# A change to a kernel

A Trainium2 kernel in Tile for eight cores. Each change is traced through the code before it is run; then its result is given, and at the end why.

## The inputs

From the reference program:

~~~python
kernel_name = 'mk_cond_seq_d1_seqx_r4_6c8ee7'
~~~

The reference program's inputs, by name, type and shape, before any split over the cores:

~~~text
x: bfloat16 [32, 256, 288]
cond_1152: bfloat16 [32, 288]
L0_cond_W_qkv: bfloat16 [288, 864]
L0_cond_b_qkv: bfloat16 [864]
L0_cond_W_proj: bfloat16 [288, 288]
L0_cond_b_proj: bfloat16 [288]
L0_cond_W_fc1: bfloat16 [288, 1152]
L0_cond_b_fc1: bfloat16 [1152]
L0_cond_W_fc2: bfloat16 [1152, 288]
L0_cond_b_fc2: bfloat16 [288]
L0_cond_W_ada: bfloat16 [288, 1728]
L0_cond_b_ada: bfloat16 [1728]
~~~

## The kernel

This version passes the check below. Parts that the changes do not touch are left out, as marked.

~~~python
from concourse import mybir
import concourse.bass as bass
from concourse.libnrt import ArmIdentity
from concourse.kernels.custom_comms.operand import get_peer_info
ET = mybir.EngineType
AF = mybir.ActivationFunctionType
ALU = mybir.AluOpType
BF = mybir.dt.bfloat16
F32 = mybir.dt.float32
NB = 4
C = 288
H = 16
D = 18
FF = 1152
NC_ARMS = 128
SHIFT = 40.0
RC_LO, RC_HI = 1e-30, 1e25
PIECES = [(0, 0, 1), (0, 1, 2), (1, 0, 2), (2, 0, 2), (3, 0, 1), (3, 1, 2)]
def input_shard_spec():
    sh = ("core_a", "core_b", "hbm")
    return {"x": (sh, None, None), "cond_1152": (sh, None)}
class Plan:
    LAT = 130
    FILL, COLD = 150, 5100.0
    def __init__(self, fill, busy=None, free=None):
        self.ops, self.fill = [], fill
        self.busy, self.free = dict(busy or {}), list(free or [0.0] * 8)
        self.cold = busy is not None and free is None
    def add(self, eng, dur, fn, deps, rank, take=(), give=()):
        self.ops.append((eng, dur, fn, [d for d in deps if d is not None], rank, take, give))
        return len(self.ops) - 1
    def place(self, take, t):
        free, used, units = self.free, set(), []
        for size in take:
            if size == 2:
                cand = [(max(free[2 * p], free[2 * p + 1]), p, (2 * p, 2 * p + 1)) for p in range(4)
                        if free[2 * p] is not None and free[2 * p + 1] is not None and 2 * p not in used]
            else:
                cand = [(free[k], -k if free[k ^ 1] is None else 8 - k, (k,)) for k in range(8)
                        if free[k] is not None and k not in used]
            if not cand:
                return None
            at, _, banks = min((max(f + self.LAT, t), o, u) for f, o, u in cand)
            t = max(t, at)
            used.update(banks)
            units.append(banks)
        return t, units
    def emit(self):
        ops, n = self.ops, len(self.ops)
# ... lines 50 to 53 left out
                users[d].append(i)
        ready = {i for i in range(n) if not left[i]}
        def start(i):
            eng, _, _, deps, _, take, _ = ops[i]
            t = busy.get(eng, 0.0)
            for d in deps:
                t = max(t, fin[d] + (self.LAT if ops[d][0] != eng else 0 if eng == "PE" else 60))
            return self.place(take, t) if take else (t, [])
        self.fin = fin
        order, done = [], 0
        while done < n:
            best = {}
            for i in ready:
                at = start(i)
                if at is not None:
                    key = (at[0], ops[i][4], i, at[1])
                    if ops[i][0] not in best or key < best[ops[i][0]]:
                        best[ops[i][0]] = key
            t, _, i, got = min(best.values())
            eng, dur, _, _, _, take, give = ops[i]
            if eng == "PE":
                t0 = busy.get(eng, 0.0)
                cold = self.cold and t < self.COLD
                idle = [(f, -k) for k, f in enumerate(free) if f is not None and f + self.LAT <= t0]
                if idle:
                    for _ in range(int((t - t0) / 213 if cold else (t - t0 - 100) / self.FILL)):
                        order.append((t0, len(order), None, -min(idle)[1]))
            done += 1
            fin[i] = busy[eng] = t + dur
            ready.discard(i)
            units[i] = got
# ... lines 85 to 95 left out
        for _, _, i, bank in sorted(order, key=lambda o: o[:2]):
# ... lines 97 to 103 left out
def kernel(tc, ins, outs):
    nc = tc.nc
    x, cond = ins["x"], ins["cond_1152"]
    wqkv_d, bqkv_d = ins["L0_cond_W_qkv"], ins["L0_cond_b_qkv"]
    wproj_d, bproj_d = ins["L0_cond_W_proj"], ins["L0_cond_b_proj"]
    wfc1_d, bfc1_d = ins["L0_cond_W_fc1"], ins["L0_cond_b_fc1"]
# ... lines 110 to 113 left out
    PSUM = bass.MemoryType.PSUM
    with (
        tc.tile_pool(name="const", bufs=1) as cp,
        tc.tile_pool(name="work", bufs=2) as wp,
        tc.tile_pool(name="small", bufs=6) as sp,
        tc.tile_pool(name="dram", bufs=1, space=bass.MemoryType.DRAM) as dp,
        tc.tile_pool(name="psum", bufs=1, space=PSUM) as pp,
    ):
        PS = pp.tile([128, 8, 512], F32, name="PS")
        PB = PS[:].bitcast(BF)
        cin = cp.tile([4, C], BF, name="cin")
        xt = [cp.tile([128, 2, C], BF, name=f"xt{b}") for b in range(NB)]
        wada = cp.tile([97, 3, 6 * C], BF, name="wada")
        wqkv = cp.tile([96, 3, 3 * C], BF, name="wqkv")
        wpad = cp.tile([96, 3, 2, H, 32], BF, name="wpad")
        wproj = cp.tile([97, 3, C], BF, name="wproj")
        wfc1 = cp.tile([128, 3, FF], BF, name="wfc1")
        wfc2 = cp.tile([128, 9, C], BF, name="wfc2")
        brow = cp.tile([1, 2 * C], BF, name="brow")
        browp = cp.tile([1, 2, H, 32], BF, name="browp")
        qkb = cp.tile([128, 4, 2, 1], F32, name="qkb")
        bvb = cp.tile([128, C], BF, name="bvb")
        bf1b = cp.tile([128, 9], BF, name="bf1b")
        bf1 = cp.tile([128, 9], F32, name="bf1")
        bf2 = cp.tile([128, C], BF, name="bf2")
        gb2 = cp.tile([128, NB, C], BF, name="gb2")
        warm = cp.tile([128, 256], BF, name="warm")
        ident = cp.tile([128, 128], BF, name="ident")
        mhalf = cp.tile([128, 2, 1], F32, name="mhalf")
        one = cp.tile([128, 1], F32, name="one")
        oneb = cp.tile([1, 1], BF, name="oneb")
        csT = cp.tile([97, 3, 4], BF, name="csT")
        aone = cp.tile([128, 2, 3, 4], F32, name="aone")
        adaT = cp.tile([128, 4, 3, 4], F32, name="adaT")
        grow = cp.tile([4, 2, C], BF, name="grow")
        gdram = dp.tile([4, 2, C], BF, name="gdram")
        gbc = cp.tile([128, NB, 2, C], BF, name="gbc")
        wpj = cp.tile([97, NB, 3, C], BF, name="wpj")
        hT = [cp.tile([96, 3, 256], BF, name=f"hT{b}") for b in range(NB)]
        h2T = [cp.tile([128, 3, 512], BF, name=f"h2T{p}") for p in range(2)]
        oT = [cp.tile([97, 3, 256], BF, name=f"oT{b}") for b in range(NB)]
        vt = [cp.tile([128, 2, H, D + 1], BF, name=f"vt{b}") for b in range(NB)]
        x2 = [cp.tile([128, 2, C], BF, name=f"x2{b}") for b in range(NB)]
        x2g = [cp.tile([128, 2, C], BF, name=f"x2g{b}") for b in range(NB)]
        mine = [cp.tile([128, 2, C], BF, name=f"mine{b}") for b in range(NB)]
        rcall = cp.tile([128, NB, 2, H, 1], F32, name="rcall")
        every = [cp.tile([128, 7, j1 - j0, C], BF, name=f"every{b}_{j0}") for b, j0, j1 in PIECES]
        q0, q1 = nc.sync, nc.scalar
        def rows(w, p):
            return w.rearrange("(k p) n -> p k n", p=p)
        def load_split(dst, w):
            q0.dma_start(out=dst[:, 0:2, :], in_=rows(w[0:256, :], 128))
            for i in range(4):
                q0.dma_start(out=dst[32 * i:32 * i + 32, 2, :], in_=w[256:288, :])
        q1.dma_start(out=cin[:], in_=cond[:, :])
        q1.dma_start(out=brow[0:1, 0:2 * C], in_=bqkv_d[None, 0:2 * C])
        q0.dma_start(out=xt[0][:], in_=x[0].rearrange("(p j) c -> p j c", j=2))
        q0.dma_start(out=wada[0:96, :, 0:2 * C], in_=rows(wada_d, 96)[:, :, 0:2 * C])
        q0.dma_start(out=wada[96:97, 2, :], in_=bada_d[None, :])
        q0.dma_start(out=wqkv[:], in_=rows(wqkv_d, 96))
        q0.dma_start(out=bvb[:], in_=bqkv_d[2 * C:3 * C].partition_broadcast(128))
        for b in range(1, NB):
            q0.dma_start(out=xt[b][:], in_=x[b].rearrange("(p j) c -> p j c", j=2))
        q0.dma_start(out=wada[0:96, :, 2 * C:6 * C], in_=rows(wada_d, 96)[:, :, 2 * C:6 * C])
        q0.dma_start(out=wproj[0:96, :, :], in_=rows(wproj_d, 96))
        q0.dma_start(out=wproj[96:97, 2, :], in_=bproj_d[None, :])
        q0.dma_start(out=bf2[:], in_=bfc2_d[:].partition_broadcast(128))
        load_split(wfc1, wfc1_d)
        q0.dma_start(out=bf1b[:], in_=bfc1_d.rearrange("(f p) -> p f", p=128))
        q0.dma_start(out=wfc2[:], in_=rows(wfc2_d, 128))
        nc.vector.memset(warm[:], 0.0)
# ... lines 185 to 197 left out
        def kk(k):
            return 97 if k == 2 else 96
# ... lines 200 to 203 left out
        ):
            def fill(bank):
                nc.tensor.matmul(PS[:, bank, 0:256], warm[:, 0:128], warm[:, 0:256], start=True, stop=True)
            def f32(bank, *shape, p=128):
                n = 1
                for k in shape:
                    n *= k
                v = PS[0:p, bank, 0:n]
                if len(shape) == 2:
                    return v.rearrange("p (a b) -> p a b", a=shape[0])
                if len(shape) == 3:
                    return v.rearrange("p (a b c) -> p a b c", a=shape[0], b=shape[1])
                return v
            def b16(bank, a, b, p=128):
                return PB[0:p, bank, 0:a * b].rearrange("p (a b) -> p a b", a=a)
            plan = Plan(fill, {"PE": 700.0})
            def on(eng, dur, fn, deps, rank, take=(), give=()):
                return plan.add(eng, dur, fn, deps, rank, take, give)
            def arrival(t):
                return on(f"dma{t}", t, None, [], 0)
            def ada_pair(slot, v, deps, rank):
                h = {}
                if slot:
                    spans = [(0, 128, 0, 0), (0, 128, 1, 128)] + [(32 * i, 32, 2, 256) for i in range(4)]
                else:
                    spans = [(0, 96, i, 96 * i) for i in range(3)]
                top = 128 if slot else 96
                def mm(banks):
                    h["ps"] = f32(banks[0], 2, 3, 4)
                    for s in range(2):
                        for p0, m, ck, col in spans:
                            for k in range(3):
                                c0 = (v + s) * C + col
                                nc.tensor.matmul(h["ps"][p0:p0 + m, s, ck], wada[0:kk(k), k, c0:c0 + m],
                                                 csT[0:kk(k), k, :], start=k == 0, stop=k == 2)
                a = on("PE", 1000 if slot else 500, mm, deps, rank, [1])
                return on("DVE", 110, lambda: nc.vector.tensor_tensor(
                    adaT[0:top, slot:slot + 2], h["ps"][0:top], aone[0:top], op=ALU.add), [a], rank, give=[(a, 0)])
            def cond_chain(rank):
                h = {}
                def tr(banks):
                    h["ps"] = b16(banks[0], 3, 4, p=96)
                    for k in range(3):
                        nc.tensor.transpose(h["ps"][:, k, :], cin[:, k * 96:(k + 1) * 96], ident[0:4, 0:4])
                def th():
                    h["th"] = sp.tile([96, 3, 4], F32, name="th")
                    nc.scalar.activation(h["th"][:], h["ps"], AF.Tanh, scale=0.5)
                def half():
                    h["half"] = sp.tile([96, 3, 4], F32, name="half")
                    nc.vector.tensor_scalar(h["half"][:], h["ps"], 0.5, None, op0=ALU.mult)
                a = on("PE", 80, tr, [arrival(3600)], rank, [1])
                b = on("ACT", 100, th, [a], rank)
                c = on("DVE", 80, half, [a], rank)
                return on("DVE", 80, lambda: nc.vector.scalar_tensor_tensor(
                    csT[0:96, :, :], h["th"][:], 1.0, h["half"][:], op0=ALU.add, op1=ALU.mult),
                    [b, c], rank, give=[(a, 0)])
            def gates(deps, rank):
                ends = []
                for gi, v in ((0, 2), (1, 5)):
                    h = {}
                    def mm(banks, h=h, v=v):
                        h["ps"] = f32(banks[0], C, p=4)
                        for k in range(3):
                            nc.tensor.matmul(h["ps"], csT[0:kk(k), k, :], wada[0:kk(k), k, v * C:(v + 1) * C],
                                             start=k == 0, stop=k == 2)
                    a = on("PE", 450, mm, deps, rank, [1])
                    ends.append(on("DVE", 365, lambda h=h, gi=gi: nc.vector.tensor_copy(grow[:, gi, :], h["ps"]),
                                   [a], rank, give=[(a, 0)]))
# ... lines 272 to 275 left out
                return on("SP", 5500, bounce, ends, rank)
            def fold(b, deps, rank):
                def f(k):
                    nc.gpsimd.tensor_tensor(wpj[0:kk(k), b, k, :], wproj[0:kk(k), k, :],
                                            gbc[0:kk(k), b, 0, :], op=ALU.mult)
                ops = [on("Pool", 690, lambda k=k: f(k), deps, rank) for k in range(3)]
                on("DVE", 220, lambda: nc.vector.tensor_tensor(gb2[:, b], bf2[:], gbc[:, b, 1, :], op=ALU.mult),
                   deps, b + 3.2)
                return ops
            def stats(h, src, j):
                if j == 0:
                    h["mv"] = sp.tile([128, 2, 2], F32, name="mv")
                    h["st"] = sp.tile([128, 2, 6], F32, name="st")
                nc.vector.bn_stats(h["st"][:, j], src[:, j, :])
                if j == 1:
                    for i in range(2):
                        nc.vector.bn_aggr(h["mv"][:, i], h["st"][:, i])
            def rstd(h):
                h["rs"] = sp.tile([128, 2, 1], F32, name="rs")
                nc.gpsimd.tensor_scalar(h["rs"][:], h["mv"][:, :, 1:2], 1e-6, None, op0=ALU.add)
                nc.gpsimd.tensor_tensor(h["rs"][:], h["rs"][:], mhalf[:], op=ALU.pow)
            def normalize(h, src, on_dve, wide):
                xn = h["xn"] = wp.tile([128, 2, 384], BF, name="xn", bufs=6)
                if not on_dve:
                    nm = sp.tile([128, 2, 1], F32, name="nm")
                    nc.gpsimd.tensor_tensor(nm[:], h["mv"][:, :, 0:1], h["rs"][:], op=ALU.mult)
                    nc.gpsimd.tensor_scalar(nm[:], nm[:], -1.0, None, op0=ALU.mult)
                for j in range(2):
                    if wide:
                        parts = [(xn[:, j, 0:256], src[:, j, 0:256]),
                                 (xn[:, j, 256:384].rearrange("p (r c) -> p r c", r=4),
                                  src[:, j, None, 256:288].to_broadcast([128, 4, 32]))]
                    else:
                        parts = [(xn[:, j, 0:C], src[:, j])]
                    for o, i in parts:
                        if on_dve:
                            nc.vector.tensor_scalar(o, i, h["mv"][:, j, 0:1], h["rs"][:, j],
                                                    op0=ALU.subtract, op1=ALU.mult)
                        else:
                            nc.gpsimd.tensor_scalar(o, i, h["rs"][:, j], nm[:, j], op0=ALU.mult, op1=ALU.add)
            def turn(h, s_sh, bank):
                w = h["w"] = 128 if s_sh else 96
                tp = h["tp"] = b16(bank, 3, 256, p=w)
                for j in range(2):
                    for k in range(3):
                        nc.tensor.transpose(tp[:, k, j * 128:(j + 1) * 128], h["xn"][:, j, k * w:(k + 1) * w], ident[:])
            def modulate(h, dst, k, b, s_sh, eng):
                sh, sc = adaT[0:h["w"], s_sh, k, b:b + 1], adaT[0:h["w"], s_sh + 1, k, b:b + 1]
                if eng == "ACT":
                    nc.scalar.activation(dst[:, k], h["tp"][:, k], AF.Identity, bias=sh, scale=sc)
                else:
                    nc.vector.tensor_scalar(dst[:, k], h["tp"][:, k], sc, sh, op0=ALU.mult, op1=ALU.add)
            def norm_ops(src, deps, rank, on_dve, wide):
                h = {}
                a = on("DVE", 370, lambda: stats(h, src, 0), deps[:1] if wide else deps, rank)
                a = on("DVE", 530, lambda: stats(h, src, 1), [a] + deps, rank)
                a = on("Pool", 850, lambda: rstd(h), [a], rank)
                if on_dve:
                    a = on("DVE", 930 if wide else 560, lambda: normalize(h, src, True, wide), [a], rank)
                else:
                    a = on("Pool", 2000 if wide else 1600, lambda: normalize(h, src, False, wide), [a], rank)
                return h, a
            def turn_ops(h, dst, b, s_sh, deps, ada, rank, engs):
                a = on("PE", 400, lambda banks: turn(h, s_sh, banks[0]), deps, rank, [1])
                return [on(e, 320 if e == "DVE" else 450, lambda k=k, e=e: modulate(h, dst, k, b, s_sh, e),
                           [a, ada], rank, give=[(a, 0)] if k == 2 else ())
                        for k, e in enumerate(engs)]
            def h2view(b):
                return h2T[b // 2][:, :, (b % 2) * 256:(b % 2) * 256 + 256]
            def windows(src):
                return bass.AP(src.tensor, src.offset, [list(src.ap[0]), [C, 2], [D, 8], [1, D]])
            def pad_ops(k, half, eng, deps, rank):
                def f():
                    e = nc.vector if eng == "DVE" else nc.gpsimd
                    c0 = half * 8 * D
                    e.tensor_copy(wpad[:, k, :, 8 * half:8 * half + 8, 0:D], windows(wqkv[:, k, c0:c0 + 32]))
                return on(eng, 210 if eng == "DVE" else 620, f, deps, rank)
            def bias_ops(deps, rank):
                h = {}
                def mm(banks):
                    h["ps"] = f32(banks[0], 4, 2, 1)
                    for g in range(4):
                        for s in range(2):
                            nc.tensor.matmul(h["ps"][:, g, s], browp[0:1, s, 4 * g:4 * g + 4].rearrange(
                                "p h d -> p (h d)"), oneb[:], start=True, stop=True)
                def pad():
                    src = brow[0:1, 0:32]
                    nc.gpsimd.tensor_copy(
                        browp[:, :, :, 0:D],
                        bass.AP(src.tensor, src.offset, [list(src.ap[0]), [C, 2], [D, H], [1, D]]))
                a = on("Pool", 1100, pad, deps, rank)
                a = on("PE", 250, mm, [a], rank, [1])
                return on("DVE", 75, lambda: nc.vector.tensor_copy(qkb[:], h["ps"]), [a], rank, give=[(a, 0)])
            def qk_mm(h, b, g, bank):
                h["ps"] = ps = f32(bank, 2, 256)
                for s in range(2):
                    for k in range(3):
                        nc.tensor.matmul(ps[:, s, :], wpad[:, k, s, 4 * g:4 * g + 4].rearrange("p h d -> p (h d)"),
                                         hT[b][:, k, :], start=k == 0, stop=k == 2)
            def qk_out_act(h, qk, g):
                for s in range(2):
                    nc.scalar.activation(qk[:, g, s], h["ps"][:, s], AF.Identity, bias=qkb[:, g, s])
            def qk_out(h, qk, g):
                nc.vector.tensor_tensor(qk[:, g], h["ps"], qkb[:, g].to_broadcast([128, 2, 256]), op=ALU.add)
            def v_mm(h, b, j, bank):
                h["ps"] = ps = f32(bank, C)
                for k in range(3):
                    nc.tensor.matmul(ps, hT[b][:, k, j * 128:(j + 1) * 128], wqkv[:, k, 2 * C:3 * C],
                                     start=k == 0, stop=k == 2)
            def v_out(h, b, j):
                nc.vector.tensor_tensor(
                    vt[b][:, j, :, 0:D], h["ps"].rearrange("p (h d) -> p h d", h=H),
                    bvb[:].rearrange("p (h d) -> p h d", h=H), op=ALU.add)
            def score_mm(h, qk, g, banks):
                for i in range(2):
                    h[g, i] = PS[:, banks[i]:banks[i] + 2, :].rearrange("p m (t q) -> p m t q", t=2)
                for kt in range(2):
                    for m in range(4):
                        r = 32 * m
                        nc.tensor.matmul(h[g, m // 2][:, m % 2, kt, :], qk[r:r + 32, g, 1, kt * 128:(kt + 1) * 128],
                                         qk[r:r + 32, g, 0, :], start=True, stop=True)
            def score_exp(h, pt, g, i):
                h0 = 4 * g + 2 * i
                nc.scalar.activation(pt[:, h0:h0 + 2], h[g, i], AF.Exp, bias=-SHIFT, scale=D ** -0.5)
            def pv_mm(h, b, j, pt, bank):
                ops = h[j] = f32(bank, H, D + 1)
                for hd in range(H):
# ... lines 403 to 405 left out
            def pv_out(h, b, j, osb):
                nc.vector.tensor_tensor(
                    osb[:, j, :].rearrange("p (h d) -> p h d", h=H), h[j][:, :, 0:D],
                    rcall[:, b, j].to_broadcast([128, H, D]), op=ALU.mult)
            def o_turn(h, osb, bank):
                tp = h["tp"] = b16(bank, 3, 256, p=96)
                for j in range(2):
                    for k in range(3):
                        nc.tensor.transpose(tp[:, k, j * 128:(j + 1) * 128], osb[:, j, k * 96:(k + 1) * 96], ident[:])
            def proj_mm(h, b, j, bank):
                ps = h["pj", j] = f32(bank, C)
                for k in range(3):
# ... lines 418 to 423 left out
            turns = [0]
            def next_bank():
                turns[0] = (turns[0] + 1) % 8
                return turns[0]
            def exact_batch(b):
                h = {}
                qk = wp.tile([128, 4, 2, 256], BF, name="qk")
                for g in range(4):
                    qk_mm(h, b, g, next_bank())
                    qk_out(h, qk, g)
                pt = wp.tile([128, H, 2, 256], BF, name="pt")
                for hd in range(H):
                    r, g = 32 * (hd % 4), hd // 4
                    for j in range(2):
                        ps = f32(next_bank(), 256)
                        nc.tensor.matmul(ps, qk[r:r + 32, g, 0, j * 128:(j + 1) * 128], qk[r:r + 32, g, 1, :],
                                         start=True, stop=True)
                        mx = sp.tile([128, 1], F32, name="mx")
                        nc.vector.tensor_reduce(mx[:], ps, axis=mybir.AxisListType.X, op=ALU.max)
                        nc.vector.tensor_scalar(mx[:], mx[:], -(D ** -0.5), None, op0=ALU.mult)
                        pr = wp.tile([128, 256], BF, name="pr")
                        nc.scalar.activation(pr[:], ps, AF.Exp, bias=mx[:], scale=D ** -0.5)
                        tp = b16(next_bank(), 2, 128)
                        for kt in range(2):
                            nc.tensor.transpose(tp[:, kt, :], pr[:, kt * 128:(kt + 1) * 128], ident[:])
                        nc.vector.tensor_copy(pt[:, hd, :, j * 128:(j + 1) * 128], tp)
                osb = wp.tile([128, 2, C], BF, name="osb", bufs=4)
                for j in range(2):
                    pv_mm(h, b, j, pt, next_bank())
                    nc.vector.reciprocal(rcall[:, b, j], h[j][:, :, D:D + 1])
                    pv_out(h, b, j, osb)
                o_turn(h, osb, next_bank())
                nc.vector.tensor_copy(oT[b][0:96, :, :], h["tp"])
                for j in range(2):
                    proj_mm(h, b, j, next_bank())
                    proj_out(h, b, j)
                    x2g_add(b, j)
                n = {}
                stats(n, x2[b], 0)
                stats(n, x2[b], 1)
                rstd(n)
                normalize(n, x2[b], True, True)
                return n
            gls = [wp.tile([128, 9, 512], BF, name="gl") for _ in range(2)]
            def fc1_mm(h, b0, nb, f0, banks):
                toks = h2T[b0 // 2][:, :, (b0 % 2) * 256:(b0 % 2 + nb) * 256]
                for i in range(3):
                    h[f0 + i] = f32(banks[i], 256 * nb)
                for i in range(3):
                    f = f0 + i
                    for k in range(2):
                        nc.tensor.matmul(h[f], wfc1[:, k, f * 128:(f + 1) * 128], toks[:, k, :],
                                         start=k == 0, stop=False)
                for i in range(3):
                    f = f0 + i
                    r = 32 * i
                    nc.tensor.matmul(h[f], wfc1[r:r + 32, 2, f * 128:(f + 1) * 128], toks[r:r + 32, 2, :],
                                     start=False, stop=True)
            def gelu(h, b0, nb, f):
                nc.scalar.activation(gls[b0 // 2][:, f, (b0 % 2) * 256:(b0 % 2 + nb) * 256], h[f],
                                     AF.Gelu_apprx_tanh, bias=bf1[:, f:f + 1])
            def fc1_ops(b0, nb, deps, rank, first=None):
                h, ends = {}, []
                for f0 in (0, 3, 6):
                    a = on("PE", 2080 if nb == 2 else 1150, lambda banks, f0=f0: fc1_mm(h, b0, nb, f0, banks), deps,
                           rank + f0 * .01, [1, 1, 1])
                    for i in range(3):
                        f = f0 + i
                        ends.append(on("ACT", (572 if nb == 2 else 360) + (1300 if first and f == 0 else 0),
                                       lambda f=f: gelu(h, b0, nb, f), [a] + (first or []), rank + f * .001,
                                       give=[(a, i)]))
                return ends
            def fc2_mm(h, b, j, fs, bank):
                t0 = (b % 2) * 256 + j * 128
                if bank is not None:
# ... lines 499 to 501 left out
            def fc2_out(h, b, j):
                tmp = wp.tile([128, C], BF, name="tmp")
# ... lines 504 to 533 left out
            qks = [wp.tile([128, 4, 2, 256], BF, name="qk") for _ in range(0)]
# ... lines 535 to 539 left out
            pads = [[pad_ops(k, half, "DVE" if half == 0 else "Pool", [wq], -75 + half) for k in range(3)]
                    for half in range(2)]
# ... lines 542 to 544 left out
            gate1 = [None]
            def prepare(b, after):
                if b:
                    norm[b] = norm_ops(xt[b], [arr[b], after], b - 2.2, False, False)
                else:
                    norm[0] = norm_ops(xt[0], [arr[0]], -85, True, False)
                h, a = norm[b]
                turned[b] = turn_ops(h, hT[b], b, 0, [a], ada1, b - 1.4 if b else -78,
                                     ("DVE", "ACT", "DVE") if b == 0 else ("DVE",) * 3)
            prepare(0, None)
            more = {}
            late_by = 1.6
            def attend(b):
                h = {}
                ends = []
                qkh = {}
                def qk_first(h_, g, bank):
                    if "qk" not in qkh:
                        qkh["qk"] = wp.tile([128, 4, 2, 256], BF, name="qk")
                    qk_mm(h_, b, g, bank)
                for g in range(4):
                    hh = {}
                    a = on("PE", 790, lambda banks, hh=hh, g=g: qk_first(hh, g, banks[0]), turned[b] + pads[g // 2],
                           b - 0.95 + 0.25 * g, [1])
                    act = g == 3 or (b == 0 and g == 1)
                    ends.append(on("ACT" if act else "DVE", 720 if act else 605, lambda hh=hh, g=g, act=act: (
                        qk_out_act if act else qk_out)(hh, qkh["qk"], g), [a, biased], b - 0.94 + 0.25 * g,
                        give=[(a, 0)]))
                    if b == 0 and g == 1:
                        gate1[0] = ends[0]
                vds = []
                for j in range(2):
                    hv = {}
                    a = on("PE", 450, lambda banks, hv=hv, j=j: v_mm(hv, b, j, banks[0]), turned[b] + [wq], b + 0.1, [1])
                    vds.append(on("DVE", 370, lambda hv=hv, j=j: v_out(hv, b, j), [a, ones_v[b]], b + 0.11,
                                  give=[(a, 0)]))
                exs, scores = [], []
                def ex_first(g, i):
                    if "pt" not in h:
                        h["pt"] = wp.tile([128, H, 2, 256], BF, name="pt")
                    score_exp(h, h["pt"], g, i)
                for g in range(4):
                    a = on("PE", 480, lambda banks, g=g: score_mm(h, qkh["qk"], g, banks), [ends[g]], b + g * .25 - 100, [2, 2])
                    scores.append(a)
                    for i in range(2):
                        exs.append(on("ACT", 904, lambda g=g, i=i: ex_first(g, i), [a], b + g * .25 + i * .01,
                                      give=[(a, i)]))
                oms = []
                def om_first(j):
                    if "osb" not in h:
                        h["osb"] = wp.tile([128, 2, C], BF, name="osb", bufs=4)
                    pv_out(h, b, j, h["osb"])
# ... lines 597 to 602 left out
                a = on("DVE", 465, lambda: nc.vector.tensor_copy(oT[b][0:96, :, :], h["tp"]), [a, ones_o[b]],
                       b + late_by + .01, give=[(a, 0)])
# ... lines 605 to 612 left out
            bf1c = on("DVE", 70, lambda: nc.vector.tensor_copy(bf1[:], bf1b[:]), [arrival(14000)], 0.9)
            more["fold"] = [fold(b, [gbar], b + 0.5) for b in range(NB)]
            xns2, h2d, allom = [], {}, []
            for b in range(NB):
# ... lines 617 to 619 left out
                    prepare(2, turned[1][0])
                    prepare(3, turned[2][0])
                allom += oms
                h, a = norm_ops(x2[b], ds, b + late_by + .2, b == NB - 1, True)
                xns2.append(h)
                last_norm = a
                if b < 3:
                    h2d[b] = turn_ops(h, h2view(b), b, 2, [a], ada2, b + late_by + .4, ("DVE",) * 3)
            fl = {}
            def flag_vec():
                lim = sp.tile([128, NB * 2 * H], F32, name="lim")
                fl["cnt"] = sp.tile([128, 1], F32, name="cnt")
                rcf = rcall[:].rearrange("p b j h o -> p (b j h o)")
                nc.vector.tensor_scalar(lim[:], rcf, RC_LO, RC_HI, op0=ALU.max, op1=ALU.min)
                nc.vector.scalar_tensor_tensor(lim[:], lim[:], 1.0, rcf, op0=ALU.mult, op1=ALU.not_equal,
                                               accum_out=fl["cnt"][:])
            def flag_sum(banks):
                fl["ps"] = f32(banks[0], 1, p=1)
                nc.tensor.matmul(fl["ps"], fl["cnt"][:], one[:], start=True, stop=True)
            def flag_out():
                fl["flag"] = sp.tile([1, 1], mybir.dt.int32, name="flag")
                nc.vector.tensor_copy(fl["flag"][:], fl["ps"])
# ... lines 642 to 656 left out
                turned3 = turn_ops(norms[3], h2view(3), 3, 2, [earlier(last_norm)], None, -10, ("DVE", "ACT", "DVE"))
# ... lines 658 to 684 left out
~~~

## The check

Each version is built for the chip and then run in the instruction-level simulator with its race detector on. The run must end, and the outputs must be finite and agree with the reference within bounds. A version can fail by a data race, a semaphore race, a deadlock, NaN or inf, wrong values, a read of memory that it has not written, or a refusal by the build. The simulator fills memory that was never written with NaN and refuses most reads of bytes that still belong to an earlier tile. Tile gives a tile its slot at its first write; tiles of one tag take their slots in the order in which the code first writes them, while other ready work may be reordered; a deadlock over slots is found when the kernel is built. The race detector takes semaphore waits and drains, with what follows from them, as order. Queue order serves between TensorE's matmuls and transposes, except in the row-tile case below; on another engine it does not order a compute instruction's write after an earlier compute instruction's read, whatever the distance. It also counts as data races, when nothing orders them, two engines on one PSUM bank and 32-partition quadrant, reads included; two matmuls from different row tiles of one tiling mode into one bank and quadrant; and two Pool instructions in which different Q7 cores both read or both write the same 16 partitions, the cores being counted from each operand's start partition. A wait on an engine's compute instruction covers its earlier compute instructions. Most reads of SBUF or PSUM bytes last written under another tensor's name are refused, padding included.

## Change 1, to the kernel above

~~~diff
--- before.py
+++ after.py
@@ -20,14 +20,14 @@
     sh = ("core_a", "core_b", "hbm")
     return {"x": (sh, None, None), "cond_1152": (sh, None)}
 class Plan:
-    LAT = 130
+    LAT, TURN, STAY = 130, 109, 0.15
     FILL, COLD = 150, 5100.0
     def __init__(self, fill, busy=None, free=None):
         self.ops, self.fill = [], fill
         self.busy, self.free = dict(busy or {}), list(free or [0.0] * 8)
         self.cold = busy is not None and free is None
-    def add(self, eng, dur, fn, deps, rank, take=(), give=()):
-        self.ops.append((eng, dur, fn, [d for d in deps if d is not None], rank, take, give))
+    def add(self, eng, dur, fn, deps, rank, take=(), give=(), mode="ww"):
+        self.ops.append((eng, dur, fn, [d for d in deps if d is not None], rank, take, give, mode))
         return len(self.ops) - 1
     def place(self, take, t):
         free, used, units = self.free, set(), []
@@ -54,23 +54,24 @@
                 users[d].append(i)
         ready = {i for i in range(n) if not left[i]}
         def start(i):
-            eng, _, _, deps, _, take, _ = ops[i]
+            eng, _, _, deps, _, take = ops[i][:6]
             t = busy.get(eng, 0.0)
             for d in deps:
                 t = max(t, fin[d] + (self.LAT if ops[d][0] != eng else 0 if eng == "PE" else 60))
             return self.place(take, t) if take else (t, [])
         self.fin = fin
-        order, done = [], 0
+        order, done, now = [], 0, "w"
         while done < n:
             best = {}
             for i in ready:
                 at = start(i)
                 if at is not None:
-                    key = (at[0], ops[i][4], i, at[1])
+                    turns = ops[i][0] == "PE" and ops[i][7][0] != now
+                    key = (at[0], ops[i][4] + turns * self.STAY, i, at[1])
                     if ops[i][0] not in best or key < best[ops[i][0]]:
                         best[ops[i][0]] = key
             t, _, i, got = min(best.values())
-            eng, dur, _, _, _, take, give = ops[i]
+            eng, dur, _, _, _, take, give, mode = ops[i]
             if eng == "PE":
                 t0 = busy.get(eng, 0.0)
                 cold = self.cold and t < self.COLD
@@ -78,6 +79,8 @@
                 if idle:
                     for _ in range(int((t - t0) / 213 if cold else (t - t0 - 100) / self.FILL)):
                         order.append((t0, len(order), None, -min(idle)[1]))
+                dur += (mode[0] != now) * self.TURN
+                now = mode[1]
             done += 1
             fin[i] = busy[eng] = t + dur
             ready.discard(i)
@@ -124,8 +127,8 @@
         cin = cp.tile([4, C], BF, name="cin")
         xt = [cp.tile([128, 2, C], BF, name=f"xt{b}") for b in range(NB)]
         wada = cp.tile([97, 3, 6 * C], BF, name="wada")
-        wqkv = cp.tile([96, 3, 3 * C], BF, name="wqkv")
-        wpad = cp.tile([96, 3, 2, H, 32], BF, name="wpad")
+        wqkv = cp.tile([128, 3, 3 * C], BF, name="wqkv")
+        wpad = cp.tile([128, 3, 2, H, 32], BF, name="wpad")
         wproj = cp.tile([97, 3, C], BF, name="wproj")
         wfc1 = cp.tile([128, 3, FF], BF, name="wfc1")
         wfc2 = cp.tile([128, 9, C], BF, name="wfc2")
@@ -149,7 +152,7 @@
         gdram = dp.tile([4, 2, C], BF, name="gdram")
         gbc = cp.tile([128, NB, 2, C], BF, name="gbc")
         wpj = cp.tile([97, NB, 3, C], BF, name="wpj")
-        hT = [cp.tile([96, 3, 256], BF, name=f"hT{b}") for b in range(NB)]
+        hT = [cp.tile([128, 3, 256], BF, name=f"hT{b}") for b in range(NB)]
         h2T = [cp.tile([128, 3, 512], BF, name=f"h2T{p}") for p in range(2)]
         oT = [cp.tile([97, 3, 256], BF, name=f"oT{b}") for b in range(NB)]
         vt = [cp.tile([128, 2, H, D + 1], BF, name=f"vt{b}") for b in range(NB)]
@@ -161,16 +164,16 @@
         q0, q1 = nc.sync, nc.scalar
         def rows(w, p):
             return w.rearrange("(k p) n -> p k n", p=p)
-        def load_split(dst, w):
+        def load_split(dst, w, copies):
             q0.dma_start(out=dst[:, 0:2, :], in_=rows(w[0:256, :], 128))
-            for i in range(4):
+            for i in range(copies):
                 q0.dma_start(out=dst[32 * i:32 * i + 32, 2, :], in_=w[256:288, :])
         q1.dma_start(out=cin[:], in_=cond[:, :])
         q1.dma_start(out=brow[0:1, 0:2 * C], in_=bqkv_d[None, 0:2 * C])
         q0.dma_start(out=xt[0][:], in_=x[0].rearrange("(p j) c -> p j c", j=2))
         q0.dma_start(out=wada[0:96, :, 0:2 * C], in_=rows(wada_d, 96)[:, :, 0:2 * C])
         q0.dma_start(out=wada[96:97, 2, :], in_=bada_d[None, :])
-        q0.dma_start(out=wqkv[:], in_=rows(wqkv_d, 96))
+        load_split(wqkv, wqkv_d, 2)
         q0.dma_start(out=bvb[:], in_=bqkv_d[2 * C:3 * C].partition_broadcast(128))
         for b in range(1, NB):
             q0.dma_start(out=xt[b][:], in_=x[b].rearrange("(p j) c -> p j c", j=2))
@@ -178,7 +181,7 @@
         q0.dma_start(out=wproj[0:96, :, :], in_=rows(wproj_d, 96))
         q0.dma_start(out=wproj[96:97, 2, :], in_=bproj_d[None, :])
         q0.dma_start(out=bf2[:], in_=bfc2_d[:].partition_broadcast(128))
-        load_split(wfc1, wfc1_d)
+        load_split(wfc1, wfc1_d, 4)
         q0.dma_start(out=bf1b[:], in_=bfc1_d.rearrange("(f p) -> p f", p=128))
         q0.dma_start(out=wfc2[:], in_=rows(wfc2_d, 128))
         nc.vector.memset(warm[:], 0.0)
@@ -217,17 +220,13 @@
             def b16(bank, a, b, p=128):
                 return PB[0:p, bank, 0:a * b].rearrange("p (a b) -> p a b", a=a)
             plan = Plan(fill, {"PE": 700.0})
-            def on(eng, dur, fn, deps, rank, take=(), give=()):
-                return plan.add(eng, dur, fn, deps, rank, take, give)
+            def on(eng, dur, fn, deps, rank, take=(), give=(), mode="ww"):
+                return plan.add(eng, dur, fn, deps, rank, take, give, mode)
             def arrival(t):
                 return on(f"dma{t}", t, None, [], 0)
             def ada_pair(slot, v, deps, rank):
                 h = {}
-                if slot:
-                    spans = [(0, 128, 0, 0), (0, 128, 1, 128)] + [(32 * i, 32, 2, 256) for i in range(4)]
-                else:
-                    spans = [(0, 96, i, 96 * i) for i in range(3)]
-                top = 128 if slot else 96
+                spans = [(0, 128, 0, 0), (0, 128, 1, 128)] + [(32 * i, 32, 2, 256) for i in range(4 if slot else 2)]
                 def mm(banks):
                     h["ps"] = f32(banks[0], 2, 3, 4)
                     for s in range(2):
@@ -236,9 +235,9 @@
                                 c0 = (v + s) * C + col
                                 nc.tensor.matmul(h["ps"][p0:p0 + m, s, ck], wada[0:kk(k), k, c0:c0 + m],
                                                  csT[0:kk(k), k, :], start=k == 0, stop=k == 2)
-                a = on("PE", 1000 if slot else 500, mm, deps, rank, [1])
+                a = on("PE", 1000 if slot else 660, mm, deps, rank, [1])
                 return on("DVE", 110, lambda: nc.vector.tensor_tensor(
-                    adaT[0:top, slot:slot + 2], h["ps"][0:top], aone[0:top], op=ALU.add), [a], rank, give=[(a, 0)])
+                    adaT[:, slot:slot + 2], h["ps"], aone[:], op=ALU.add), [a], rank, give=[(a, 0)])
             def cond_chain(rank):
                 h = {}
                 def tr(banks):
@@ -294,19 +293,17 @@
                 h["rs"] = sp.tile([128, 2, 1], F32, name="rs")
                 nc.gpsimd.tensor_scalar(h["rs"][:], h["mv"][:, :, 1:2], 1e-6, None, op0=ALU.add)
                 nc.gpsimd.tensor_tensor(h["rs"][:], h["rs"][:], mhalf[:], op=ALU.pow)
-            def normalize(h, src, on_dve, wide):
+            def normalize(h, src, on_dve, copies):
+                h["copies"] = copies
                 xn = h["xn"] = wp.tile([128, 2, 384], BF, name="xn", bufs=6)
                 if not on_dve:
                     nm = sp.tile([128, 2, 1], F32, name="nm")
                     nc.gpsimd.tensor_tensor(nm[:], h["mv"][:, :, 0:1], h["rs"][:], op=ALU.mult)
                     nc.gpsimd.tensor_scalar(nm[:], nm[:], -1.0, None, op0=ALU.mult)
                 for j in range(2):
-                    if wide:
-                        parts = [(xn[:, j, 0:256], src[:, j, 0:256]),
-                                 (xn[:, j, 256:384].rearrange("p (r c) -> p r c", r=4),
-                                  src[:, j, None, 256:288].to_broadcast([128, 4, 32]))]
-                    else:
-                        parts = [(xn[:, j, 0:C], src[:, j])]
+                    parts = [(xn[:, j, 0:256], src[:, j, 0:256]),
+                             (xn[:, j, 256:256 + 32 * copies].rearrange("p (r c) -> p r c", r=copies),
+                              src[:, j, None, 256:288].to_broadcast([128, copies, 32]))]
                     for o, i in parts:
                         if on_dve:
                             nc.vector.tensor_scalar(o, i, h["mv"][:, j, 0:1], h["rs"][:, j],
@@ -314,26 +311,28 @@
                         else:
                             nc.gpsimd.tensor_scalar(o, i, h["rs"][:, j], nm[:, j], op0=ALU.mult, op1=ALU.add)
             def turn(h, s_sh, bank):
-                w = h["w"] = 128 if s_sh else 96
-                tp = h["tp"] = b16(bank, 3, 256, p=w)
+                h["tp"] = b16(bank, 3, 256)
                 for j in range(2):
                     for k in range(3):
-                        nc.tensor.transpose(tp[:, k, j * 128:(j + 1) * 128], h["xn"][:, j, k * w:(k + 1) * w], ident[:])
+                        w = 32 * h["copies"] if k == 2 else 128
+                        nc.tensor.transpose(h["tp"][0:w, k, j * 128:(j + 1) * 128],
+                                            h["xn"][:, j, k * 128:k * 128 + w], ident[:])
             def modulate(h, dst, k, b, s_sh, eng):
-                sh, sc = adaT[0:h["w"], s_sh, k, b:b + 1], adaT[0:h["w"], s_sh + 1, k, b:b + 1]
+                w = 32 * h["copies"] if k == 2 else 128
+                sh, sc = adaT[0:w, s_sh, k, b:b + 1], adaT[0:w, s_sh + 1, k, b:b + 1]
                 if eng == "ACT":
-                    nc.scalar.activation(dst[:, k], h["tp"][:, k], AF.Identity, bias=sh, scale=sc)
+                    nc.scalar.activation(dst[0:w, k], h["tp"][0:w, k], AF.Identity, bias=sh, scale=sc)
                 else:
-                    nc.vector.tensor_scalar(dst[:, k], h["tp"][:, k], sc, sh, op0=ALU.mult, op1=ALU.add)
-            def norm_ops(src, deps, rank, on_dve, wide):
+                    nc.vector.tensor_scalar(dst[0:w, k], h["tp"][0:w, k], sc, sh, op0=ALU.mult, op1=ALU.add)
+            def norm_ops(src, deps, rank, on_dve, copies):
                 h = {}
-                a = on("DVE", 370, lambda: stats(h, src, 0), deps[:1] if wide else deps, rank)
+                a = on("DVE", 370, lambda: stats(h, src, 0), deps[:1] if copies == 4 else deps, rank)
                 a = on("DVE", 530, lambda: stats(h, src, 1), [a] + deps, rank)
                 a = on("Pool", 850, lambda: rstd(h), [a], rank)
                 if on_dve:
-                    a = on("DVE", 930 if wide else 560, lambda: normalize(h, src, True, wide), [a], rank)
+                    a = on("DVE", 930, lambda: normalize(h, src, True, copies), [a], rank)
                 else:
-                    a = on("Pool", 2000 if wide else 1600, lambda: normalize(h, src, False, wide), [a], rank)
+                    a = on("Pool", 2000, lambda: normalize(h, src, False, copies), [a], rank)
                 return h, a
             def turn_ops(h, dst, b, s_sh, deps, ada, rank, engs):
                 a = on("PE", 400, lambda banks: turn(h, s_sh, banks[0]), deps, rank, [1])
@@ -366,25 +365,40 @@
                 a = on("Pool", 1100, pad, deps, rank)
                 a = on("PE", 250, mm, [a], rank, [1])
                 return on("DVE", 75, lambda: nc.vector.tensor_copy(qkb[:], h["ps"]), [a], rank, give=[(a, 0)])
-            def qk_mm(h, b, g, bank):
-                h["ps"] = ps = f32(bank, 2, 256)
+            def qk_mm(h, b, g0, bank):
                 for s in range(2):
-                    for k in range(3):
-                        nc.tensor.matmul(ps[:, s, :], wpad[:, k, s, 4 * g:4 * g + 4].rearrange("p h d -> p (h d)"),
-                                         hT[b][:, k, :], start=k == 0, stop=k == 2)
+                    for i in range(2):
+                        ps, g = h[g0 + i, s] = PS[:, bank + s, 256 * i:256 * i + 256], g0 + i
+                        for k in range(2):
+                            nc.tensor.matmul(ps, wpad[:, k, s, 4 * g:4 * g + 4].rearrange("p h d -> p (h d)"),
+                                             hT[b][:, k, :], start=k == 0, stop=False)
+                for i in range(2):
+                    h[g0 + i] = PS[:, bank:bank + 2, 256 * i:256 * i + 256]
+            def qk_rest(h, b, g0):
+                for g in (g0, g0 + 1):
+                    for s in range(2):
+                        r = 32 * s
+                        nc.tensor.matmul(h[g, s][0], wpad[r:r + 32, 2, s, 4 * g:4 * g + 4].rearrange("p h d -> p (h d)"),
+                                         hT[b][r:r + 32, 2, :], start=False, stop=True)
             def qk_out_act(h, qk, g):
                 for s in range(2):
-                    nc.scalar.activation(qk[:, g, s], h["ps"][:, s], AF.Identity, bias=qkb[:, g, s])
+                    nc.scalar.activation(qk[:, g, s], h[g][:, s], AF.Identity, bias=qkb[:, g, s])
             def qk_out(h, qk, g):
-                nc.vector.tensor_tensor(qk[:, g], h["ps"], qkb[:, g].to_broadcast([128, 2, 256]), op=ALU.add)
-            def v_mm(h, b, j, bank):
-                h["ps"] = ps = f32(bank, C)
-                for k in range(3):
-                    nc.tensor.matmul(ps, hT[b][:, k, j * 128:(j + 1) * 128], wqkv[:, k, 2 * C:3 * C],
-                                     start=k == 0, stop=k == 2)
+                nc.vector.tensor_tensor(qk[:, g], h[g], qkb[:, g].to_broadcast([128, 2, 256]), op=ALU.add)
+            def v_mm(h, b, banks):
+                for j in range(2):
+                    h["v", j] = f32(banks[j], C)
+                    for k in range(2):
+                        nc.tensor.matmul(h["v", j], hT[b][:, k, j * 128:(j + 1) * 128], wqkv[:, k, 2 * C:3 * C],
+                                         start=k == 0, stop=False)
+            def v_rest(h, b):
+                for j in range(2):
+                    r = 32 * j
+                    nc.tensor.matmul(h["v", j], hT[b][r:r + 32, 2, j * 128:(j + 1) * 128],
+                                     wqkv[r:r + 32, 2, 2 * C:3 * C], start=False, stop=True)
             def v_out(h, b, j):
                 nc.vector.tensor_tensor(
-                    vt[b][:, j, :, 0:D], h["ps"].rearrange("p (h d) -> p h d", h=H),
+                    vt[b][:, j, :, 0:D], h["v", j].rearrange("p (h d) -> p h d", h=H),
                     bvb[:].rearrange("p (h d) -> p h d", h=H), op=ALU.add)
             def score_mm(h, qk, g, banks):
                 for i in range(2):
@@ -425,12 +439,18 @@
             def next_bank():
                 turns[0] = (turns[0] + 1) % 8
                 return turns[0]
+            def next_pair():
+                turns[0] = (turns[0] | 1) + 2
+                return (turns[0] - 1) % 8
             def exact_batch(b):
                 h = {}
                 qk = wp.tile([128, 4, 2, 256], BF, name="qk")
-                for g in range(4):
-                    qk_mm(h, b, g, next_bank())
-                    qk_out(h, qk, g)
+                for g0 in (0, 2):
+                    bank = next_pair()
+                    qk_mm(h, b, g0, bank)
+                    qk_rest(h, b, g0)
+                    for g in (g0, g0 + 1):
+                        qk_out(h, qk, g)
                 pt = wp.tile([128, H, 2, 256], BF, name="pt")
                 for hd in range(H):
                     r, g = 32 * (hd % 4), hd // 4
@@ -462,7 +482,7 @@
                 stats(n, x2[b], 0)
                 stats(n, x2[b], 1)
                 rstd(n)
-                normalize(n, x2[b], True, True)
+                normalize(n, x2[b], True, 4)
                 return n
             gls = [wp.tile([128, 9, 512], BF, name="gl") for _ in range(2)]
             def fc1_mm(h, b0, nb, f0, banks):
@@ -485,8 +505,8 @@
             def fc1_ops(b0, nb, deps, rank, first=None):
                 h, ends = {}, []
                 for f0 in (0, 3, 6):
-                    a = on("PE", 2080 if nb == 2 else 1150, lambda banks, f0=f0: fc1_mm(h, b0, nb, f0, banks), deps,
-                           rank + f0 * .01, [1, 1, 1])
+                    a = on("PE", 1940 if nb == 2 else 1030, lambda banks, f0=f0: fc1_mm(h, b0, nb, f0, banks), deps,
+                           rank + f0 * .01, [1, 1, 1], mode="wt")
                     for i in range(3):
                         f = f0 + i
                         ends.append(on("ACT", (572 if nb == 2 else 360) + (1300 if first and f == 0 else 0),
@@ -545,9 +565,9 @@
             gate1 = [None]
             def prepare(b, after):
                 if b:
-                    norm[b] = norm_ops(xt[b], [arr[b], after], b - 2.2, False, False)
+                    norm[b] = norm_ops(xt[b], [arr[b], after], b - 2.2, False, 2)
                 else:
-                    norm[0] = norm_ops(xt[0], [arr[0]], -85, True, False)
+                    norm[0] = norm_ops(xt[0], [arr[0]], -85, True, 2)
                 h, a = norm[b]
                 turned[b] = turn_ops(h, hT[b], b, 0, [a], ada1, b - 1.4 if b else -78,
                                      ("DVE", "ACT", "DVE") if b == 0 else ("DVE",) * 3)
@@ -563,28 +583,30 @@
                         qkh["qk"] = wp.tile([128, 4, 2, 256], BF, name="qk")
                     qk_mm(h_, b, g, bank)
                 for g in range(4):
-                    hh = {}
-                    a = on("PE", 790, lambda banks, hh=hh, g=g: qk_first(hh, g, banks[0]), turned[b] + pads[g // 2],
-                           b - 0.95 + 0.25 * g, [1])
+                    if g % 2 == 0:
+                        hh = {}
+                        a = on("PE", 1050, lambda banks, hh=hh, g=g: qk_first(hh, g, banks[0]),
+                               turned[b] + pads[g // 2], b - 0.95 + 0.25 * g, [2])
+                        c = on("PE", 262, lambda hh=hh, g=g: qk_rest(hh, b, g), [a], b - 0.94 + 0.25 * g, mode="tt")
                     act = g == 3 or (b == 0 and g == 1)
                     ends.append(on("ACT" if act else "DVE", 720 if act else 605, lambda hh=hh, g=g, act=act: (
-                        qk_out_act if act else qk_out)(hh, qkh["qk"], g), [a, biased], b - 0.94 + 0.25 * g,
-                        give=[(a, 0)]))
+                        qk_out_act if act else qk_out)(hh, qkh["qk"], g), [c, biased] + ends[g - 1:g] * (g % 2),
+                        b - 0.94 + 0.25 * g, give=[(a, 0)] if g % 2 else ()))
                     if b == 0 and g == 1:
                         gate1[0] = ends[0]
                 vds = []
-                for j in range(2):
-                    hv = {}
-                    a = on("PE", 450, lambda banks, hv=hv, j=j: v_mm(hv, b, j, banks[0]), turned[b] + [wq], b + 0.1, [1])
-                    vds.append(on("DVE", 370, lambda hv=hv, j=j: v_out(hv, b, j), [a, ones_v[b]], b + 0.11,
-                                  give=[(a, 0)]))
+                a = on("PE", 600, lambda banks: v_mm(h, b, banks), turned[b] + [wq], b + 0.1, [1, 1])
+                c = on("PE", 148, lambda: v_rest(h, b), [a], b + 0.1, mode="tt")
+                for j in range(2):
+                    vds.append(on("DVE", 370, lambda j=j: v_out(h, b, j), [c, ones_v[b]], b + 0.11, give=[(a, j)]))
                 exs, scores = [], []
                 def ex_first(g, i):
                     if "pt" not in h:
                         h["pt"] = wp.tile([128, H, 2, 256], BF, name="pt")
                     score_exp(h, h["pt"], g, i)
                 for g in range(4):
-                    a = on("PE", 480, lambda banks, g=g: score_mm(h, qkh["qk"], g, banks), [ends[g]], b + g * .25 - 100, [2, 2])
+                    a = on("PE", 262, lambda banks, g=g: score_mm(h, qkh["qk"], g, banks), [ends[g]],
+                           b + g * .25 - 100, [2, 2], mode="tt")
                     scores.append(a)
                     for i in range(2):
                         exs.append(on("ACT", 904, lambda g=g, i=i: ex_first(g, i), [a], b + g * .25 + i * .01,
@@ -620,7 +642,7 @@
                     prepare(2, turned[1][0])
                     prepare(3, turned[2][0])
                 allom += oms
-                h, a = norm_ops(x2[b], ds, b + late_by + .2, b == NB - 1, True)
+                h, a = norm_ops(x2[b], ds, b + late_by + .2, b == NB - 1, 4)
                 xns2.append(h)
                 last_norm = a
                 if b < 3:
~~~

### Trace

1. The diff, hunk by hunk.
- `Plan` gains `TURN`, `STAY`, an op field `mode` and `now`; only ranks, durations and PE order change.
- `wqkv`, `wpad` and `hT` grow from 96 to 128 partitions.
- `load_split` takes `copies`; `wqkv` is loaded with 2, `wfc1` with 4.
- `ada_pair` slot 0 uses 128/128/32x2 spans, and its DVE add covers all 128 partitions.
- `normalize`, `turn`, `modulate`, `norm_ops` use `copies` (2 or 4).
- `qk_mm` handles two groups `g` in a bank pair, and `qk_rest` adds the 32-row remainder. `v_mm`/`v_rest` do the same over two banks.
- `next_pair`, `exact_batch`, `attend`, `prepare` follow. `score_mm` and `fc1_ops` change duration and mode.
- `pad_ops` is in no hunk, though both of its operands change shape.

2. Scheduler. `ops[i][:6]` unpacks six fields, and the later unpack takes eight, as appended. Does another hidden unpack of seven fields remain in `emit`? Its left-out lines cannot be judged. `turns * self.STAY` is a Boolean times a float. For `mode="wt"`, `now` becomes "t". An op with an empty `take` on PE, such as `qk_rest`, goes through `(t, [])`. This only orders PE work; dependencies keep `qk_rest` after `qk_mm`.

3. Space. Per partition `wqkv` is 3·864·2 = 5184 bytes, `wpad` 3·2·16·32·2 = 6144, `hT` 1536, all unchanged. A tile with fewer partitions reserves the same bytes on all 128, so there is no growth.

4. Weight load. `load_split(wqkv, wqkv_d, 2)` does `dst[:, 0:2, :]` from channels 0..255 over 128 partitions. For `i` = 0 and 1 it then writes `dst[32 * i:32 * i + 32, 2, :]`, which is partitions 0..31 and 32..63 of block 2. Partitions 64..127 of `wqkv[:, 2, :]` receive no DMA. Before the change, `rows(wqkv_d, 96)` filled all 96 partitions of all three blocks. Which readers touch block 2?

5. `v_rest` reads `wqkv[r:r + 32, 2, 2 * C:3 * C]` with `r` = 0 and 32, both loaded. `v_mm` reads only `k` = 0 and 1. Those are covered.

6. `pad_ops` runs for `k in range(3)`, both halves:
`e.tensor_copy(wpad[:, k, :, 8 * half:8 * half + 8, 0:D], windows(wqkv[:, k, c0:c0 + 32]))`.
`windows` keeps `list(src.ap[0])`, now 128 partitions. For `k` = 0 and 1 the source is complete. For `k` = 2, `half` = 0 the DVE reads partitions 0..127 of `wqkv[:, 2]`, columns 0..143 and 288..431; `half` = 1 on Pool reads columns 144..287 and 432..575. Partitions 64..127 are read on both.
Who writes those bytes under the name `wqkv`? The only printed writer is `load_split`, ending at partition 63. Startup lines are left out, but no hunk alters them, and the old tile needed no other writer because its load was complete. The printed lines leave 64 partitions never written before this read.

7. Does the copied junk matter later? `qk_rest` reads `wpad[r:r + 32, 2, s, ...]` with `r` = 0 and 32, so the bad `wpad` rows are not multiplied. The read itself remains: the check names a read of memory that the version has not written as a failure, and that memory holds NaN.

8. `ada_pair` slot 0. The spans write block `ck` = 2 on partitions 0..63 only, while the add reads `h["ps"]` on all 128. Does it read unwritten PSUM? The first fills, from t0 = 700, pick `-min(idle)[1]` = 7 and write `PS[:, 7, 0:256]` with zeros on 128 partitions. `place` also prefers bank 7 (`8 - k` = 1). The columns needed are 0..23, so on that schedule the extra rows are finite. Other banks depend on unseen lines; this stays a possibility. `modulate` never uses the rows, its `w` being 64 for `k` = 2.

9. Norm path. For `copies` = 2, `xn[:, j, 256:320]` is written and `turn` reads `256:320`. It writes 64 partitions of `tp` block 2, and `modulate` reads `0:w` = 64. `hT` block 2 is thus written on 0..63, and `qk_rest` and `v_rest` read 0..63. Closed by `w = 32 * h["copies"] if k == 2 else 128`.

10. `qk_mm`, `s` = 0, `g0` = 0, bank B:
- `i` = 0: columns 0..255, `k` = 0 starts, `k` = 1 accumulates, group still open.
- `i` = 1: columns 256..511 of the same bank, `k` = 0 with `start=k == 0`.
The Trainium skill's PSUM page states that such a first matmul clears the written-bits of the whole 2 KiB bank over the quadrants written. All bits of `i` = 0 clear. `s` = 1 repeats this in bank B+1.
`qk_rest` then writes group `g0` with `start=False`: clear bits mean overwrite. Group `g0` keeps only its last 32 channels and loses 256. Group `g0 + 1` adds properly. This repeats for `g0` = 2 and every batch: by that page, finite wrong scores on the chip.

11. Row tiles in `qk_rest`: `s` = 0 uses row 0 into bank B, `s` = 1 uses row 32 into B+1, for both groups. Different row tiles never share a bank. `v_rest` likewise has row 32·j into `banks[j]`. Closed by `r = 32 * s` matching `bank + s`.

12. Readers of the pair. Could ACT and DVE read bank B together for `b` = 0, groups 0 and 1? The odd group depends on `ends[g - 1:g]`, and both follow `c`, after all rest matmuls. The bank is given back only by the odd group. Ordered.

13. `next_pair`: from 0, `(0 | 1) + 2` = 3, returns bank 2; next 5, bank 4; then 7, bank 6; then 9, bank 0. Always an even pair within 8. The tuple `h[g, s][0]` is the PSUM view, because the chained assignment stores the pair.

14. Forecast. Two faults stand on every schedule. The pad copies read `wqkv[64:128, 2]` never written, and in the plan those with `half` = 0 precede the first `qk_mm` through `pads[g // 2]`. The cleared bits corrupt q and k only later. The earlier one should be reported first, as a read of unwritten memory.

Verdict before the run: it reads memory that it has not written, or goes out of bounds (chance of passing: 4 in 100).

### Result

The version deadlocked.

~~~text
concourse.bass_interp.DeadlockException: Deadlock detected!
Tile qk_732 (needed by I-769, InstTensorTensor from kernel.py::387) is waiting for a slot of tag 'qk' (without tag= or offset=, a tile's tag is its name) of pool 'work' (bufs=2); all of that tag's slots are held by qk_485, qk_663.
If the tiles on a line above must be live at the same time, raise bufs= for their tag or give some of them another tag.
Core 0, ins I-774, InstTensorTensor from kernel.py::400 deadlocked waiting for instruction I-769, InstTensorTensor from kernel.py::387 to start in instruction I-774
Core 0, ins I-776, InstTensorTensor from kernel.py::387 deadlocked waiting for instruction I-769, InstTensorTensor from kernel.py::387 to start in instruction I-776
Core 0, ins I-776, InstTensorTensor from kernel.py::387 deadlocked waiting for instruction I-774, InstTensorTensor from kernel.py::400 to start in instruction I-776
Core 0, ins I-793, InstTensorTensor from kernel.py::437 deadlocked waiting for instruction I-776, InstTensorTensor from kernel.py::387 to start in instruction I-793
Core 0, ins I-794, InstTensorTensor from kernel.py::437 deadlocked waiting for instruction I-793, InstTensorTensor from kernel.py::437 to start in instruction I-794
Core 0, ins I-796, InstMatmult from kernel.py::409 deadlocked waiting for instruction I-774, InstTensorTensor from kernel.py::400 to complete in instruction I-796
Core 0, ins I-797, InstMatmult from kernel.py::409 deadlocked waiting for instruction I-769, InstTensorTensor from kernel.py::387 to complete in instruction I-797
Core 0, ins I-797, InstMatmult from kernel.py::409 deadlocked waiting for instruction I-776, InstTensorTensor from kernel.py::387 to complete in instruction I-797
Core 0, ins I-797, InstMatmult from kernel.py::409 deadlocked waiting for instruction I-796, InstMatmult from kernel.py::409 to start in instruction I-797
Core 0, ins I-798, InstMatmult from kernel.py::409 deadlocked waiting for instruc
~~~

## Trying a fix

`qk_732` needs a slot at I-769 (`qk_out`), while `qk_485` and `qk_663` hold both. I-774 (`v_out`) queues behind I-769 on DVE; the score matmul I-796 waits for I-774, I-797 for I-769 and I-776. A slot frees only after its tile's last score, so a queued score closes the cycle; the message is cut. `Plan` ignores `qk` slots, and `[2]` for `qk_mm` lets it take pairs that `score_mm`'s `[2, 2]` awaits. Here the edge goes on `qk_mm` of batch b, after the scores of b - 2; waiting at `qk_out` would hold pairs. Steps 6 and 10 hold too: copy only loaded rows, start each bank once. To close step 8's doubt, its add skips partitions 64 to 127 of block 2.

~~~diff
--- before.py
+++ after.py
@@ -237,6 +237,9 @@
                                                  csT[0:kk(k), k, :], start=k == 0, stop=k == 2)
                 a = on("PE", 1000 if slot else 660, mm, deps, rank, [1])
-                return on("DVE", 110, lambda: nc.vector.tensor_tensor(
-                    adaT[:, slot:slot + 2], h["ps"], aone[:], op=ALU.add), [a], rank, give=[(a, 0)])
+                def add_one():
+                    for w, c0, c1 in ((128, 0, 2), (128 if slot else 64, 2, 3)):
+                        nc.vector.tensor_tensor(adaT[0:w, slot:slot + 2, c0:c1], h["ps"][0:w, :, c0:c1],
+                                                aone[0:w, :, c0:c1], op=ALU.add)
+                return on("DVE", 110, add_one, [a], rank, give=[(a, 0)])
             def cond_chain(rank):
                 h = {}
@@ -348,5 +351,6 @@
                     e = nc.vector if eng == "DVE" else nc.gpsimd
                     c0 = half * 8 * D
-                    e.tensor_copy(wpad[:, k, :, 8 * half:8 * half + 8, 0:D], windows(wqkv[:, k, c0:c0 + 32]))
+                    w = 64 if k == 2 else 128
+                    e.tensor_copy(wpad[0:w, k, :, 8 * half:8 * half + 8, 0:D], windows(wqkv[0:w, k, c0:c0 + 32]))
                 return on(eng, 210 if eng == "DVE" else 620, f, deps, rank)
             def bias_ops(deps, rank):
@@ -372,5 +376,5 @@
                         for k in range(2):
                             nc.tensor.matmul(ps, wpad[:, k, s, 4 * g:4 * g + 4].rearrange("p h d -> p (h d)"),
-                                             hT[b][:, k, :], start=k == 0, stop=False)
+                                             hT[b][:, k, :], start=i == 0 and k == 0, stop=False)
                 for i in range(2):
                     h[g0 + i] = PS[:, bank:bank + 2, 256 * i:256 * i + 256]
@@ -575,4 +579,5 @@
             more = {}
             late_by = 1.6
+            held = {}
             def attend(b):
                 h = {}
@@ -587,5 +592,5 @@
                         hh = {}
                         a = on("PE", 1050, lambda banks, hh=hh, g=g: qk_first(hh, g, banks[0]),
-                               turned[b] + pads[g // 2], b - 0.95 + 0.25 * g, [2])
+                               turned[b] + pads[g // 2] + held.get(b - 2, []), b - 0.95 + 0.25 * g, [2])
                         c = on("PE", 262, lambda hh=hh, g=g: qk_rest(hh, b, g), [a], b - 0.94 + 0.25 * g, mode="tt")
                     act = g == 3 or (b == 0 and g == 1)
@@ -601,4 +606,5 @@
                     vds.append(on("DVE", 370, lambda j=j: v_out(h, b, j), [c, ones_v[b]], b + 0.11, give=[(a, j)]))
                 exs, scores = [], []
+                held[b] = scores
                 def ex_first(g, i):
                     if "pt" not in h:
~~~

All four `score_mm` of batch b - 2 now precede any `qk_mm` of batch b in the emitted order, so with two slots every wait for `qk` points backward. One start per bank leaves the second group's bits clear, so its first matmul overwrites and the first group's sum survives. The pad copy and the add read only written rows. The main risk is the planner's new order: `pt` also has two slots and no edge, and its `pv_mm` operations are partly left out. Chance of passing: 77 in 100.

The patched version stopped with an error in the simulator.

~~~text
concourse.bass_interp.WorkerFailure: Worker process crashed during simulation: 1 (exit code 1), 2 (exit code 1), 3 (exit code 1), 4 (exit code 1), 5 (exit code 1), 6 (exit code 1), 7 (exit code 1), 8 (exit code 1)
Worker 1 raised RuntimeError: I-335: start=False matmul into PS_108 outside an open accumulation group in that PSUM bank (none started, already stopped, or the data belongs to another group): missing start=True?
(The other workers' errors are in this exception's `raised`, and on stderr.)
~~~

### A second try, on top of the first

The run shows the deadlock gone and step 10's cure falling short. I-335 is a `start=False` matmul with no open group of its own. The changed `qk_mm` opens columns 0 to 255 of a bank, and group `g0 + 1` then enters columns 256 to 511 with `start=i == 0 and k == 0`, false for it. The message names no line, so this match is likely. Restoring its start alone brings back step 10: group `g0` is still open when it is cleared, and `qk_rest` adds later. The repair must close one group per bank before the next opens. `qk_mm` now runs `g0` with both 32-row remainders, then opens `g0 + 1`, which `qk_rest` closes. The remainders keep their row tiles and banks. `v_mm` already has one group per bank.

~~~diff
--- before.py
+++ after.py
@@ -371,14 +371,16 @@
                 return on("DVE", 75, lambda: nc.vector.tensor_copy(qkb[:], h["ps"]), [a], rank, give=[(a, 0)])
             def qk_mm(h, b, g0, bank):
-                for s in range(2):
-                    for i in range(2):
+                for i in range(2):
+                    for s in range(2):
                         ps, g = h[g0 + i, s] = PS[:, bank + s, 256 * i:256 * i + 256], g0 + i
                         for k in range(2):
                             nc.tensor.matmul(ps, wpad[:, k, s, 4 * g:4 * g + 4].rearrange("p h d -> p (h d)"),
-                                             hT[b][:, k, :], start=i == 0 and k == 0, stop=False)
+                                             hT[b][:, k, :], start=k == 0, stop=False)
+                    if i == 0:
+                        qk_rest(h, b, g0, 0)
                 for i in range(2):
                     h[g0 + i] = PS[:, bank:bank + 2, 256 * i:256 * i + 256]
-            def qk_rest(h, b, g0):
-                for g in (g0, g0 + 1):
+            def qk_rest(h, b, g0, last=1):
+                for g in (g0 + last,):
                     for s in range(2):
                         r = 32 * s
~~~

Each bank now holds one open group at a time: start, add, remainder with stop, then the other half starts. The second start clears only written-bits, so the finished first half keeps its data until `qk_out` reads it. Row tiles 0 and 32 still go to different banks. New is a full-array matmul after a row-tile one in a bank; these are different tiling modes, so queue order should serve. A fault later in the run may still have been hidden. Chance of passing: 82 in 100.

The patched version passed the check.

The patched version passes and cures the fault; it was not run on a chip. No part of the first patch was tested alone; of its parts, only the edge from `held` orders the `qk` tiles. The second try's likely match is unproven: "already stopped" fits the remainder of `g0 + 1`, after that of `g0` stopped in the bank. Its "must close one group per bank" is too strong as a rule of the chip: the PSUM page allows a single start there, for groups on disjoint columns. The check refused the first try's form of it. Given up: overlap with the scores of b - 2, and batching of four remainders. `pt` has no printed edge.

## Why change 1 failed

The deciding rule comes from the check's terms and the message: a write that reuses a slot waits for the old tile's last readers, so nothing that those readers wait for may be queued behind that write. Nothing printed in `Plan` books slots of `work`. The passing kernel showed no such edge either; its planned order protected it. The change altered that order; bank pairs, new durations and `STAY` can each do so, and the runs do not tell them apart.

The first try uncovered a second refusal. By its message, the simulator accepts a `start=False` matmul only inside an accumulation group that is open in the bank. The first patch left one start for two groups, and each group's remainder still had its own `stop=True`. The message fits the second group's remainder after the first group's stop; at the second group's first matmul the first group was still open in the bank. The passing order, first group closed before the second starts, removes this. It also settles step 10: the later start clears written-bits, not the finished sums.

On a chip. The build stops while the instructions are being ordered, so no program exists and nothing reaches a chip.

The trace in hindsight. Step 2 closed the scheduler with "This only orders PE work". It assumed that a new PE order is harmless where data dependencies hold, but `emit` shares one timeline among engines and its order also fixes slot order. Step 1's "only ranks, durations and PE order change" is too narrow for the same reason: the starts on DVE and ACT, and with them the first writes of `qk`, move as well. Step 12 examined the banks of `qk_out` and never its destination. No step counted `qk` tiles: one per `attend` call and `NB = 4`, against two slots, with no printed dependency on the scores of batch b - 2. Those lines show the hazard; the exact order would need the whole plan worked through.

Step 14 ranked faults by run time, though a deadlock over slots is found at build, before any read.

Steps 6 and 10 follow from the code and the PSUM page, but the failing version's run reached neither. The patched version has neither: `w = 64 if k == 2 else 128` stops the unwritten read, and `qk_rest(h, b, g0, 0)` finishes the first group before the second start clears the bank. Step 8's doubt stayed open; the split add removes it without showing that it was a fault.

To carry over. When a change alters the ranks, durations or bank needs of a hand-made plan, count the live tiles of each rotating tag, and check that the old tile's last readers, and all that they wait for, can finish before the first write that reuses the slot. An explicit dependency secures this in every plan; without one it rests on the order that the plan happens to emit. Where two accumulation groups share a bank, follow each start and stop in issue order.
